# Early-fusion image-text transformer layer with a capacity-limited expert feed-forward

A Trainium2 kernel in raw Bass, and a series of changes to it. Each change is traced through the code, then its result is given.

The first phase walks pairs of batch elements: SP loads images and text, PE embeds patches, forms queries, keys and values and runs the attention heads, ACT takes exponentials, DVE multiplies by the bias table and Pool does the norms' power steps. PE's attention stream runs NG steps, each for two heads of one batch element and called a head below, with two slots per step, into which it puts pieces of the former pair's second MLP matmul and router and of the next pair's patch embedding. Most PE results pass through two PSUM banks, G[0] and G[1], whose order of use is fixed in ORDER. The semaphores filled and evacuated count fills and evacuations per bank, and wait_free makes PE wait until every earlier entry of a bank has been evacuated. A second phase selects rows for each expert, gathers them, applies the expert's two matmuls and scatters the results.

## The inputs

The reference program's inputs, by name, type and shape:

~~~text
x: float32 [64, 3, 224, 224]
txt: float32 [64, 32, 256]
L0_tok_W1: float32 [768, 256]
L0_tok_b1: float32 [256]
L0_tok_W2: float32 [256, 256]
L0_tok_b2: float32 [256]
L0_attn_ln1_w: float32 [256]
L0_attn_Wq: float32 [256, 256]
L0_attn_Wk: float32 [256, 256]
L0_attn_Wv: float32 [256, 256]
L0_attn_rel_bias: float32 [32, 16]
L0_attn_scale: float32 [16]
L0_attn_Wo: float32 [256, 256]
L0_attn_ln2_w: float32 [256]
L0_attn_W1: float32 [256, 1024]
L0_attn_W2: float32 [1024, 256]
L0_ffn_Wr: float32 [256, 8]
L0_ffn_W1: float32 [8, 256, 1024]
L0_ffn_b1: float32 [8, 1024]
L0_ffn_W2: float32 [8, 1024, 256]
L0_ffn_b2: float32 [8, 256]
~~~

## The kernel

This version passes the check below. Parts that the changes do not touch are left out, as marked.

~~~python
import concourse.bass as bass
from concourse import mybir
from contextlib import ExitStack
import numpy as np
def relative_bucket_runs(distances, buckets, max_distance):
    exact = buckets // 2
    n = np.arange(1, distances, dtype=np.int32)
    large = exact + (np.log(n.astype(np.float32) / np.float32(exact))
                     / np.float32(np.log(max_distance / exact)) * np.float32(buckets - exact)).astype(np.int32)
    bucket = np.where(n < exact, n, np.minimum(large, buckets - 1))
    runs = []
    for d, k in zip(n.tolist(), bucket.tolist()):
        if runs and runs[-1][2] == k:
            runs[-1][1] += 1
        else:
            runs.append([d, 1, k])
    return runs
class Chain:
    def __init__(self, eng, sem, wait_apart):
        self.wait_apart = wait_apart
        self.eng, self.sem, self.base, self.n, self.loops = eng, sem, 0, 0, []
    def step(self, ins, apart=False):
        ins.then_inc(self.sem, 1)
        self.n += 1
        value = self.base + self.n
        if apart and not isinstance(value, int):
            value = self.eng.snap(self.eng.to_reg(value))
            self.wait_apart()
        self.eng.wait_ge(self.sem, value)
    def enter(self, trip, steps):
        self.loops.append((self.base, self.n, steps))
        self.base, self.n = trip * steps + (self.base + self.n), 0
    def leave(self, trips):
        base, n, steps = self.loops.pop()
        assert self.n == steps, (self.n, steps)
        self.base, self.n = base, n + trips * steps
def early_fusion_kernel(nc, x, txt, tok_W1, tok_b1, tok_W2, tok_b2, ln1_w, Wq, Wk, Wv, rel_bias, scale, Wo,
                        ln2_w, W1, W2, Wr, fW1, fb1, fW2, fb2, out):
    F32, BF16, F16, I32, U32 = mybir.dt.float32, mybir.dt.bfloat16, mybir.dt.float16, mybir.dt.int32, mybir.dt.uint32
    ALU, ACT, AX = mybir.AluOpType, mybir.ActivationFunctionType, mybir.AxisListType
    B, C, IMG, _ = x.shape
    TXT, D = txt.shape[1], txt.shape[2]
    PS = 16
    GP = IMG // PS
    NP_ = GP * GP
    S = NP_ + TXT
    T = S // 2
    LASTP = NP_ - T
    N = B * S
    PAIRS = B // 2
    NT = 4
    W = NT * T
    NTILES = N // T
    H = scale.shape[0]
    HD = D // H
    HV = HD + 1
    HP = 64
    NBUCK = rel_bias.shape[0]
    KC = D // 128
    HID = W1.shape[1]
    MC = HID // 128
    NE = Wr.shape[1]
    CAP = max(4, -(-2 * N // NE))
    GROUPS = CAP // W
    SLOTC = CAP // T
    R = 128 // NE
    GT = NTILES // R
    SEG = GT * T
    KROW = C * PS
    HALF = PS // 2
    QW = S + T
    XW = D + NE
    LN_EPS, RMS_EPS = 1e-5, 1e-6
    LT = NTILES // GROUPS
    SAFE = 75.0
    assert CAP == GROUPS * W and T <= 128 and LASTP > 0 and NTILES == R * GT and SLOTC == 32
    xd = nc.dram_tensor("xn_rows", (N, XW), F32)
    zrow_d = nc.dram_tensor("bias_by_distance", (H, T, 2 * S - 1 + T), F32)
    mrow_d = nc.dram_tensor("bias_row_maximum", (H, S), F32)
    out_rows = out.rearrange("b s d -> (b s) d")
    ctx = ExitStack()
    with ctx:
        def sb(name, shape, dt=F32, stack=ctx):
            return stack.enter_context(nc.sbuf_tensor(name, shape, dt))
        def sem(name):
            return ctx.enter_context(nc.semaphore(name))
        logits = sb("logits", [T, NTILES, NE])
        ident = sb("ident", [128, 128])
        group_ones = sb("group_ones", [128, 128])
        earlier_ones = sb("earlier_ones", [128, 128])
        diff = sb("diff", [128, 128], I32)
        difff = sb("difff", [128, 128])
        neg_half = sb("neg_half", [T, 128])
        ln_eps = sb("ln_eps", [T, 128])
        rms_eps = sb("rms_eps", [T, 128])
        tok_p = sb("tok_p", [T, 1])
        tok_pi = sb("tok_pi", [T, 1], I32)
        diff_low = sb("diff_low", [128, 128], I32)
        iota_i = sb("iota_i", [T, 128], I32)
        iota_b = sb("iota_b", [T, 128], BF16)
        first_col = sb("first_col", [T, T])
        fb1c = sb("fb1c", [128, NE, MC])
        p1 = ExitStack()
        def s1(name, shape, dt=F32):
            return sb(name, shape, dt, p1)
        w1t = s1("w1t", [2 * KROW, HALF, D])
        w2t = s1("w2t", [128, KC, D])
        b1t = s1("b1t", [128, KC])
        b2t = s1("b2t", [T, D])
        wqkv = s1("wqkv", [128, KC, 3 * D])
        wo = s1("wo", [128, KC, D])
        w1m = s1("w1m", [128, KC, HID])
        w2m = s1("w2m", [128, MC, D])
        wr = s1("wr", [128, KC, NE])
        lnw = s1("lnw", [128, 2, KC])
        relb = s1("relb", [H, NBUCK])
        sc_col = s1("sc_col", [H, 1])
        zrow = s1("zrow", [H, 2 * S - 1])
        mrow = s1("mrow", [H, S])
        bias_t = s1("bias_t", [T, H, QW])
        sc_bc = s1("sc_bc", [T, H])
        sc_q = s1("sc_q", [T, NT, H])
        shift = s1("shift", [T, 2, H])
        img = [s1(f"img{b}", [2 * KROW, GP * IMG]) for b in range(2)]
        hid = s1("hid", [128, KC, 2 * NP_])
        h0 = s1("h0", [T, NT, D])
        xa = s1("xa", [T, NT, D])
        xs = s1("xs", [T, NT, D])
        xsT = s1("xsT", [128, KC, W])
        qkraw = s1("qkraw", [T, NT, 2 * D])
        sqb = s1("sqb", [T, 2 * D])
        logitsT = sqb[0:NE, 0:W]
        ss = s1("ss", [T, NT, 2 * H])
        rn = s1("rn", [T, NT, 2 * H])
# ... lines 135 to 159 left out
        def s2(name, shape, dt=F32):
            return sb(name, shape, dt)
        score = s2("score", [T, NTILES, NE])
        by_group = s2("by_group", [T, GT, R * NE])
# ... lines 164 to 195 left out
        def pb(name, shape):
            return ctx.enter_context(nc.psum_tensor(name, shape, F32))
        G = [pb(f"G{k}", [128, 512]) for k in range(2)]
        SC = [pb(f"SC{k}", [128, 2, 512]) for k in range(2)]
        Y = [pb(f"Y{k}", [128, 512]) for k in range(2)]
# ... lines 201 to 233 left out
        QKV = [("qk", 0), ("qk", 1), ("qk", 2), ("qk", 3), ("v", 0), ("v", 1)]
        BANKED = {
# ... lines 236 to 238 left out
            "after": ([("yT", 1), ("wo", 0), ("y2T", 0)], [("yT", 0), ("wo", 1), ("y2T", 1)]),
            "router": [("x2T", 0), ("x2T", 1), ("rtT", 0), ("rt", 0)],
        }
        EARLY = 3
        w1_blocks = lambda k, lo, hi: [("w1", m) for m in range(lo, hi) if m % 2 == k]
        body = (
            [("tok2", 0)] + BANKED["after"][0] + w1_blocks(0, 0, EARLY) + BANKED["front"][0] + BANKED["qkv"][0]
            + w1_blocks(0, EARLY, MC) + [("w2", 0), ("w2", 1)] + BANKED["router"],
            [("yT", 0), ("tok2", 1)] + BANKED["after"][1][1:] + w1_blocks(1, 0, EARLY) + BANKED["front"][1]
            + w1_blocks(1, EARLY, EARLY + 1) + BANKED["qkv"][1] + w1_blocks(1, EARLY + 1, MC) + BANKED["qkT"],
        )
        ORDER = {
            "first": ([("tok1", 0), ("tok2", 0)] + BANKED["front"][0] + BANKED["qkv"][0] + [("next", 1)],
                      [("tok1", 1), ("tok2", 1)] + BANKED["front"][1] + BANKED["qkv"][1] + BANKED["qkT"] + [("next", 0)]),
            "body": (body[0] + [("next", 1)], body[1] + [("next", 0)]),
            "final": body,
            "last": (BANKED["after"][0] + w1_blocks(0, 0, MC) + [("w2", 0), ("w2", 1)] + BANKED["router"],
                     BANKED["after"][1] + w1_blocks(1, 0, MC)),
        }
# ... lines 258 to 267 left out
            def bank(self, *key):
                return 0 if key in self.order[0] else 1
            def count(self, *key):
                k = self.bank(*key)
                return self.base[k] + (self.order[k].index(key) + 1)
            def wait_filled(self, eng, *key):
                eng.wait_ge(filled[self.bank(*key)], self.count(*key))
            def wait_evacuated(self, eng, *key):
                eng.wait_ge(evacuated[self.bank(*key)], self.count(*key))
            def wait_free(self, eng, *key):
                k = self.bank(*key)
                n = self.order[k].index(key)
                if self.kind != "first" or n >= 1:
                    eng.wait_ge(evacuated[k], self.base[k] + n)
            def g(self, *key):
                return G[self.bank(*key)]
        pe = nc.tensor
        NG = H
        def pe_block(part, key, ins):
            ins.then_inc(filled[part.bank(*key)], 1)
        def pe_transposes(part, key, src):
            part.wait_free(pe, *key)
            for t in range(NT):
                last = pe.transpose(part.g(*key)[:, t * T:(t + 1) * T], src(t), ident[0:T, 0:T])
            pe_block(part, key, last)
        def pe_tok1(part, key, steps, j):
            m = key[1]
            if steps[0] == 0:
                if m == 0:
                    for b in range(2):
                        pe.wait_ge(img_in[b], 16 * 2 * C * (j + 1))
                part.wait_free(pe, *key)
            for step_ in steps:
                b, q = step_ // HALF, step_ % HALF
                last = pe.matmul(part.g(*key)[:, b * NP_:(b + 1) * NP_], w1t[:, q, m * 128:(m + 1) * 128],
                                 img[b][:, q:q + PS * (NP_ - 1) + 1:PS], start=q == 0, stop=q == HALF - 1)
            if steps[-1] == 2 * HALF - 1:
                pe_block(part, key, last)
        def pe_tok2(part, j, b):
# ... lines 307 to 314 left out
            for half in range(2):
                n = T if half == 0 else LASTP
                at = b * NP_ + half * T
                for m in range(KC):
                    last = pe.matmul(part.g("tok2", b)[0:n, half * D:(half + 1) * D], hid[:, m, at:at + n],
                                     w2t[:, m, :], start=m == 0, stop=m == KC - 1)
            pe_block(part, ("tok2", b), last)
        def pe_xsT(part, j):
            pe.wait_ge(xs_done, j + 1)
            for c in range(KC):
                pe_transposes(part, ("xsT", c), lambda t: xs[:, t, c * 128:(c + 1) * 128])
# ... lines 326 to 342 left out
        def pe_qkT(part, j, c):
            if c == 0:
                pe.wait_ge(qk_normed, j + 1)
                pe.wait_ge(qk_copied, j + 1)
            key = ("qkT", c)
            part.wait_free(pe, *key)
            dst = part.g(*key)[:, 0:W].bitcast(F16)
            for s in range(2):
                for t in range(NT):
                    h = s * H + 2 * c
                    last = pe.transpose(dst[:, s * W + t * T:s * W + (t + 1) * T],
                                        qkp[:, t, h:h + 2, :].rearrange("p h d -> p (h d)"), ident_h[:, :])
            pe_block(part, key, last)
        def pe_scores(part, j, g, first):
            b, pair = g // (H // 2), g % (H // 2)
            if b == 0:
                part.wait_evacuated(pe, "qkT", pair)
            if not (first and g < 2):
                pe.wait_ge(exp_done, NG * j + (g - 1))
            for hh in range(2):
                lo = HP * hh
                rows = slice(lo, lo + HP)
                o = b * S
                dst = SC[g % 2]
                pe.matmul(dst[0:T, hh, 0:S], qkT[rows, pair, 1, o:o + T], qkT[rows, pair, 0, o:o + S],
                          start=True, stop=True)
                last = pe.matmul(dst[0:T, hh, S:QW], qkT[rows, pair, 1, o + T:o + S], qkT[rows, pair, 0, o + T:o + S],
                                 start=True, stop=True)
            last.then_inc(scores_done, 1)
        def pe_pv(part, j, g, hh, first):
# ... lines 373 to 376 left out
            if h == 0:
                if not (first and b == 0):
                    pe.wait_ge(y_normed, 2 * j + b)
                pe.matmul(Y[0][0:T, 0:H * HV], first_col[:, :], v1[:, 2 * b + 1, :, :].rearrange("p h d -> p (h d)"),
                          start=True, stop=False, skip_group_check=True)
            cols = slice(h * HV, (h + 1) * HV)
            pe.matmul(Y[1][0:T, cols], pm[g % 2][:, hh, T:S], v1[:, 2 * b, h, :],
                      start=h == 0, stop=False, skip_group_check=True)
            pe.matmul(Y[1][0:T, cols], pm[g % 2][:, hh, S:QW], v1[:, 2 * b + 1, h, :],
                      start=False, stop=h == H - 1, skip_group_check=True)
            last = pe.matmul(Y[0][0:T, cols], pm[g % 2][:, hh, 0:T], v1[:, 2 * b, h, :],
                             start=False, stop=h == H - 1, skip_group_check=True)
            if hh == 1:
                last.then_inc(pv_done, 1)
        def pe_w1(part, m):
            if m == 0:
                for c in range(KC):
                    part.wait_evacuated(pe, "y2T", c)
            part.wait_free(pe, "w1", m)
            for c in range(KC):
                last = pe.matmul(part.g("w1", m)[:, 0:W], w1m[:, c, m * 128:(m + 1) * 128], yT[:, c, :],
                                 start=c == 0, stop=c == KC - 1)
            pe_block(part, ("w1", m), last)
        def pe_w2(part, pieces):
            for n in pieces:
                b, t = n // 8, n // 4
                if n == 0:
                    for m in range(MC - 2, MC):
                        part.wait_evacuated(pe, "w1", m)
                if n % 8 == 0:
                    part.wait_free(pe, "w2", b)
                at = (t % 2) * D
                for m in range(2 * (n % 4), 2 * (n % 4) + 2):
                    last = pe.matmul(part.g("w2", b)[0:T, at:at + D], hT[:, m, t * T:(t + 1) * T], w2m[:, m, :],
                                     start=m == 0, stop=m == MC - 1)
                if n % 8 == 7:
                    pe_block(part, ("w2", b), last)
        SLOTS = {n: [] for n in range(2 * NG)}
        for n, slot in enumerate((0, 1, 3, 4, 5, 6, 7, 8, 9, 10)):
            SLOTS[slot].append(("w2", range(6 + n, 7 + n)))
        for slot, work in ((20, ("x2T", 0)), (21, ("x2T", 1)), (22, ("rtT", 0)), (23, ("rtT", 1)), (25, ("rt", 0))):
            SLOTS[slot].append(work)
        for m, steps in ((0, {11: 2, 12: 1, 13: 2, 14: 2, 15: 1, 16: 3, 17: 1, 18: 2, 19: 1, 24: 1}),
                         (1, {26: 3, 27: 3, 28: 3, 29: 3, 30: 2, 31: 2})):
            at = 0
            for slot, n in steps.items():
                SLOTS[slot].append(("next", m, range(at, at + n)))
                at += n
            assert at == 2 * HALF
        def pe_slot(part, j, slot):
            for work in SLOTS[slot]:
                if work[0] == "next" and part.kind != "final":
                    pe_tok1(part, ("next", work[1]), work[2], j + 1)
                elif part.kind != "first":
                    if work[0] == "w2":
                        pe_w2(part, work[1])
                    elif work[0] == "x2T":
                        pe_x2T(part, j - 1, work[1])
                    elif work[0] == "rtT":
                        pe_rtT(part, work[1])
                    elif work[0] == "rt":
                        pe_rt(part)
        def pe_attention(part, j):
            first = part.kind == "first"
            w2 = (lambda lo: None) if first else (lambda lo: pe_w2(part, range(lo, lo + 2)))
            w2(0)
            pe_qkT(part, j, 0)
            w2(2)
            pe_qkT(part, j, 1)
            pe_scores(part, j, 0, first)
            w2(4)
            pe_scores(part, j, 1, first)
            pe_qkT(part, j, 2)
            for g in range(NG):
                pe_slot(part, j, 2 * g)
                if g + 2 < NG:
                    pe_scores(part, j, g + 2, first)
                if g + 3 < H // 2:
                    pe_qkT(part, j, g + 3)
                pe_pv(part, j, g, 0, first)
                pe_slot(part, j, 2 * g + 1)
                pe_pv(part, j, g, 1, first)
        def pe_yT(part, j):
            pe.wait_ge(y_normed, 2 * (j + 1))
            for c in range(KC):
                pe_transposes(part, ("yT", c), lambda t: yn[:, t, c * 128:(c + 1) * 128])
        def pe_wo(part, j):
            for c in range(KC):
                part.wait_evacuated(pe, "yT", c)
            for b in range(2):
                part.wait_free(pe, "wo", b)
                for half in range(2):
                    t = 2 * b + half
                    for c in range(KC):
                        last = pe.matmul(part.g("wo", b)[0:T, half * D:(half + 1) * D], yT[:, c, t * T:(t + 1) * T],
                                         wo[:, c, :], start=c == 0, stop=c == KC - 1)
                pe_block(part, ("wo", b), last)
        def pe_y2T(part, j):
            for b in range(2):
                part.wait_evacuated(pe, "wo", b)
            for c in range(KC):
                pe_transposes(part, ("y2T", c), lambda t: y2[:, t, c * 128:(c + 1) * 128])
        def pe_x2T(part, j, c):
            if c == 0:
                pe.wait_ge(xn2_done, j + 2)
            pe_transposes(part, ("x2T", c), lambda t: xn2[:, t, c * 128:(c + 1) * 128])
        def pe_rtT(part, c):
            part.wait_evacuated(pe, "x2T", c)
            if c == 0:
                part.wait_free(pe, "rtT", 0)
            last = pe.matmul(part.g("rtT", 0)[0:NE, 0:W], wr[:, c, :], xsT[:, c, :], start=c == 0, stop=c == KC - 1)
            if c == KC - 1:
                pe_block(part, ("rtT", 0), last)
        def pe_rt(part):
            copied = part.count("rtT", 0)
            if not isinstance(copied, int):
                copied = pe.snap(pe.to_reg(copied))
                wait_apart(pe)
            pe.wait_ge(evacuated[part.bank("rtT", 0)], copied)
            for t in range(NT):
                last = pe.transpose(part.g("rt", 0)[0:T, t * NE:(t + 1) * NE], logitsT[:, t * T:(t + 1) * T],
                                    ident[0:NE, 0:NE])
            pe_block(part, ("rt", 0), last)
        G2 = [G[0], G[1], SC[0][:, 0, :], SC[0][:, 1, :]]
        BLK = {**{("w1", m): m for m in range(MC)}, ("w2", 0): MC, ("xT", 0): MC + 1, ("xT", 1): MC + 2,
               ("w2", 1): MC + 3}
        NBLK = len(BLK)
        assert NBLK % 4 == 0
        def bank2(key):
            return (2 + BLK[key]) % 4
        def count2(n, key):
            return n * (NBLK // 4) + ((2 + BLK[key]) // 4 + 1)
        def wait_evacuated2(eng, n, key):
            eng.wait_ge(evacuated2[bank2(key)], count2(n, key) + 1)
        def wait_free2(eng, n, key):
            eng.wait_ge(evacuated2[bank2(key)], n * (NBLK // 4) + ((2 + BLK[key]) // 4 + 1))
        def wait_apart(eng):
            eng.wait_ge(pool_consts, 6)
        block = ctx.enter_context(nc.Block())
        @block.sync
        def _(sp):
            for half in range(2):
                for c in range(C):
                    src = tok_W1[c * PS * PS:(c + 1) * PS * PS, :].rearrange("(y x) d -> y x d", x=PS)
                    lo = half * KROW + c * PS
                    sp.dma_start(w1t[lo:lo + PS, :, :], src[:, half * HALF:(half + 1) * HALF, :]).then_inc(tok_in, 16)
            def load_images(j):
                for b in range(2):
                    for half in range(2):
                        for c in range(C):
                            lo = half * KROW + c * PS
                            src = x[2 * j + b] if isinstance(j, int) else x[bass.ds(2 * j + b, 1)].rearrange("o c y x -> (o c) y x")
                            src = src[c].rearrange("(g r) x -> r g x", r=PS)
                            n = IMG - half * HALF
                            dst = img[b][lo:lo + PS, :].rearrange("p (g x) -> p g x", x=IMG)
                            sp.dma_start(dst[:, :, 0:n], src[:, :, half * HALF:]).then_inc(img_in[b], 16)
            def load_text(j):
                if not (isinstance(j, int) and j == 0):
                    sp.wait_ge(h0_kept, j)
                    sp.wait_ge(xa_done, j)
                src = txt[2 * j:2 * j + 2] if isinstance(j, int) else txt[bass.ds(2 * j, 2)]
                sp.dma_start(h0[LASTP:T, 1:NT:2, :], src.rearrange("b s d -> s b d")).then_inc(text_in, 16)
            def store_h1(part, j):
                part.wait_evacuated(sp, "w2", 1)
                dst = out_rows[bass.ds(j * W, W)] if not isinstance(j, int) else out_rows[j * W:(j + 1) * W]
                sp.dma_start(dst.rearrange("(t p) d -> p t d", p=T), hy[:, :, :]).then_inc(h1_stored, 16)
            def store_xn2(j):
                sp.wait_ge(xn2_done, j + 2)
                dst = xd[bass.ds(j * W, W), 0:D] if not isinstance(j, int) else xd[j * W:(j + 1) * W, 0:D]
                sp.dma_start(dst.rearrange("(t p) d -> p t d", p=T), xn2[:, :, :]).then_inc(xn2_stored, 16)
            load_images(0)
            sp.dma_start(w2t[:, :, :], tok_W2.rearrange("(c p) n -> p c n", p=128)).then_inc(tok_in, 16)
            sp.dma_start(b2t[:, :], tok_b2.partition_broadcast(T)).then_inc(tok_in, 16)
            load_text(0)
            for k, src in enumerate((Wq, Wk, Wv)):
                sp.dma_start(wqkv[:, :, k * D:(k + 1) * D], src.rearrange("(c p) n -> p c n", p=128)).then_inc(qkv_in, 16)
            sp.wait_ge(zrow_ready, 1)
# ... lines 554 to 572 left out
            load_text(1)
            first.wait_filled(sp, "next", 1)
            load_images(2)
            with sp.Fori(1, PAIRS - 2) as i:
# ... lines 577 to 579 left out
                store_xn2(i - 1)
                part.wait_filled(sp, "next", 1)
                load_images(i + 2)
            load_text(PAIRS - 1)
# ... lines 584 to 593 left out
            for e in range(2, NE):
                n = (e - 2) * GROUPS + GROUPS - 1
                sp.wait_ge(filled2[bank2(("w2", 1))], count2(n, ("w2", 1)))
                sp.dma_start(we1[e % 2][:, :, :], fW1[e].rearrange("(c p) n -> p c n", p=128)).then_inc(expert_in[e % 2], 16)
                sp.dma_start(we2[e % 2][:, :, :], fW2[e].rearrange("(c p) n -> p c n", p=128)).then_inc(expert_in[e % 2], 16)
# ... lines 599 to 602 left out
        def _(eng):
# ... lines 604 to 606 left out
            for m in range(KC):
                pe_tok1(part, ("tok1", m), range(2 * HALF), 0)
            for b in range(2):
                pe_tok2(part, 0, b)
# ... lines 611 to 663 left out
            def clear_list():
                pe.matmul(Y[0][0:T, 0:2 * SLOTC], zero_w[:, :], iota_b[:, 0:2 * SLOTC],
                          start=True, stop=False, skip_group_check=True)
            def list_part(k, n):
                pe.wait_ge(onehot_ready, n + 1)
                for t in range(LT):
                    last = pe.matmul(Y[0][0:T, 0:2 * SLOTC], oh_b[k][:, t, :],
                                     oh_a[k][:, t, :, :].rearrange("p a b -> p (a b)"),
                                     start=False, stop=False, skip_group_check=True)
                last.then_inc(onehot_used, 1)
            def row_transposes(k, banks):
                for c in range(KC):
                    for t in range(NT):
                        last = pe.transpose(G2[banks[c]][:, t * T:(t + 1) * T], xg[k][:, t, c * 128:(c + 1) * 128],
                                            ident[0:T, 0:T])
                    last.then_inc(filled2[banks[c]], 1)
            def w1_block(eb, n, m):
                key = ("w1", m)
                wait_free2(pe, n, key)
                for c in range(KC):
                    last = pe.matmul(G2[bank2(key)][:, 0:W], we1[eb][:, c, m * 128:(m + 1) * 128], xgT[:, c, :],
                                     start=c == 0, stop=c == KC - 1)
                last.then_inc(filled2[bank2(key)], 1)
            def group(eb, half_n, k):
# ... lines 688 to 695 left out
                for b in range(2):
                    if b == 1:
# ... lines 698 to 700 left out
                        row_transposes(1 - k, [bank2(("xT", c)) for c in range(KC)])
                    key = ("w2", b)
                    wait_free2(pe, n, key)
                    for half in range(2):
# ... lines 705 to 730 left out
        def act_evacuate(part, key, dst, cols=W):
            part.wait_filled(act, *key)
            act.copy(dst, part.g(*key)[0:dst.shape[0], 0:cols]).then_inc(evacuated[part.bank(*key)], 1)
        @block.scalar
        def _(eng):
# ... lines 736 to 744 left out
            def qkT_evacuate(eng, part, c):
                part.wait_filled(eng, "qkT", c)
                eng.copy(qkT[:, c, :, :].rearrange("p s w -> p (s w)"),
                         part.g("qkT", c)[:, 0:W].bitcast(F16)).then_inc(evacuated[part.bank("qkT", c)], 1)
            def silu(part, key):
                part.wait_filled(act, *key)
                act.activation(hid[:, key[1], :], part.g(*key)[:, 0:2 * NP_], ACT.Silu,
                               bias=b1t[:, key[1]:key[1] + 1]).then_inc(evacuated[part.bank(*key)], 1)
            def xs_transposed(part):
                for c in range(KC):
                    act_evacuate(part, ("xsT", c), xsT[:, c, :])
            def queries_keys(part, j):
                if part.kind != "first":
                    act.wait_ge(qk_normed, j)
                for t in range(NT):
                    act_evacuate(part, ("qk", t), qkraw[:, t, :], 2 * D)
                for b in range(2):
                    part.wait_filled(act, "v", b)
                    src = part.g("v", b)[0:T, :].rearrange("p (t h d) -> p t h d", t=2, d=HD)
                    act.copy(v1[:, 2 * b:2 * b + 2, :, 0:HD], src).then_inc(evacuated[part.bank("v", b)], 1)
            def high_parts(j, tiles):
                for t in tiles:
                    act.wait_ge(qk_scaled, NT * j + (t + 1))
                    src = qkraw[:, t, :].rearrange("p (h d) -> p h d", d=HD)
                    act.copy(qkp[:, t, :, 0:HD], src).then_inc(qk_high, 1)
            def exps(part, j):
                first = part.kind == "first"
                qkT_evacuate(act, part, 0)
                for g in range(NG):
                    act.wait_ge(scores_done, NG * j + (g + 1))
                    if not (first and g < 2):
                        act.wait_ge(probs_done, NG * j + (g - 1))
                    act.activation(p0[g % 2][:, :, :], SC[g % 2][0:T, :, 0:QW], ACT.Exp).then_inc(exp_done, 1)
                    if g % 2 == 0 and g + 2 < H // 2:
                        qkT_evacuate(act, part, g + 2)
                    if not first and 11 <= g < 11 + KC:
                        x2_transposed(part, g - 11)
                if part.kind != "final":
                    for m in range(KC):
                        silu(part, ("next", m))
            def squares(part):
                for b in range(2):
                    part.wait_evacuated(act, "wo", b)
                    for half in range(2):
                        t = 2 * b + half
                        last = act.activation(junk[:, t, :], y2[:, t, :], ACT.Square, scale=D ** -0.5,
                                              accum_out=ss2[:, t:t + 1])
                last.then_inc(y2_sums, 1)
            def y2_transposed(part):
                for c in range(KC):
                    act_evacuate(part, ("y2T", c), yT[:, c, :])
            def relu(part, ms):
                for m in ms:
                    part.wait_filled(act, "w1", m)
                    act.activation(hT[:, m, :], part.g("w1", m)[:, 0:W], ACT.Relu).then_inc(evacuated[part.bank("w1", m)], 1)
            def yT_evacuate(part):
                for c in range(KC):
                    act_evacuate(part, ("yT", c), yT[:, c, :])
            def x2_transposed(part, c):
                act_evacuate(part, ("x2T", c), xsT[:, c, :])
            act.wait_ge(consts_in, 16 * (6 + NE))
            part = Part("first", 0)
            for m in range(KC):
                silu(part, ("tok1", m))
            xs_transposed(part)
            queries_keys(part, 0)
            high_parts(0, range(NT))
            act.wait_ge(table_diff, 1)
            act.activation(bias_t[:, :, :], bias_t[:, :, :], ACT.Exp).then_inc(table_exp, 1)
# ... lines 814 to 836 left out
            for c in range(KC):
                x2_transposed(part, c)
            act.wait_ge(shifted, 1)
            act.activation(score[:, :, :], score[:, :, :], ACT.Exp).then_inc(exps_done, 1)
# ... lines 841 to 856 left out
        def _(eng):
# ... lines 858 to 907 left out
            def evacuate(part, key, dst, cols=W):
                part.wait_filled(dve, *key)
                dve.tensor_copy(dst, part.g(*key)[0:dst.shape[0], 0:cols]).then_inc(evacuated[part.bank(*key)], 1)
# ... lines 911 to 917 left out
            def front_a(part, j, first):
                if not first:
                    dve.wait_ge(h0_kept, j)
                for b in range(2):
# ... lines 922 to 942 left out
            def qk_norm(part, j):
                def sums(t):
                    part.wait_evacuated(dve, "qk", t)
                    step(dve.tensor_tensor(sqb[:, :], qkraw[:, t, :], qkraw[:, t, :], ALU.mult))
                    return dve.reduce_sum(ss[:, t, :], sqb[:, :].rearrange("p (h d) -> p h d", d=HD), AX.X)
# ... lines 948 to 963 left out
                for t in range(NT):
                    dve.wait_ge(qk_high, NT * j + (t + 1))
                    for s, at in ((0, HD), (H, 2 * HD)):
                        src = qkraw[:, t, s * HD:(s + H) * HD].rearrange("p (h d) -> p h d", d=HD)
                        dve.tensor_tensor(qkp[:, t, s:s + H, at:at + HD], src, qkp[:, t, s:s + H, 0:HD], ALU.subtract)
                    last = dve.tensor_copy(qkp[:, t, H:2 * H, HD:2 * HD], qkp[:, t, H:2 * H, 0:HD])
                last.then_inc(qk_normed, 1)
            def qkT_evacuate(part, c):
                part.wait_filled(dve, "qkT", c)
                dve.tensor_copy(qkT[:, c, :, :].rearrange("p s w -> p (s w)"),
                                part.g("qkT", c)[:, 0:W].bitcast(F16)).then_inc(evacuated[part.bank("qkT", c)], 1)
            def normalise_outputs(j, b):
                dve.wait_ge(pv_done, NG * j + (NG // 2) * (b + 1))
                for half in range(2):
                    y = Y[half][0:T, 0:H * HV].rearrange("p (h d) -> p h d", d=HV)
                    last = dve.reciprocal(yrec[:, half, :], y[:, :, HD])
                step(last)
                for half in range(2):
                    y = Y[half][0:T, 0:H * HV].rearrange("p (h d) -> p h d", d=HV)
                    dst = yn[:, 2 * b + half, :].rearrange("p (h d) -> p h d", d=HD)
                    last = dve.tensor_tensor(dst, y[:, :, 0:HD],
                                             yrec[:, half, :].unsqueeze(2).to_broadcast([T, H, HD]), ALU.mult)
                last.then_inc(y_normed, 1)
            def relu(part, ms):
                for m in ms:
                    part.wait_filled(dve, "w1", m)
                    dve.tensor_scalar(hT[:, m, :], part.g("w1", m)[:, 0:W], 0.0, None,
                                      ALU.max).then_inc(evacuated[part.bank("w1", m)], 1)
            def mlp_out(part, j, b):
                dve.wait_ge(r2_done, j + 1)
                dve.wait_ge(hy_done, 2 * (j + 1))
                part.wait_filled(dve, "w2", b)
                for half in range(2):
                    t = 2 * b + half
                    last = dve.scalar_tensor_tensor(hy[:, t, :], part.g("w2", b)[0:T, half * D:(half + 1) * D],
                                                    r2[:, t:t + 1], hy[:, t, :], ALU.mult, ALU.add)
                last.then_inc(evacuated[part.bank("w2", b)], 1)
                if b == 1:
                    part.wait_evacuated(dve, "w2", b)
                    stats(hy, mv2, ln2_stats)
            def second_norm(part, j):
                dve.wait_ge(ln2_scales, j + 1)
                dve.wait_ge(xn2_stored, 16 * (j + 1))
                for t in range(NT):
                    last = dve.tensor_scalar(xn2[:, t, :], hy[:, t, :], mv2[:, t, 0:1], rstd2[:, t:t + 1],
                                             ALU.subtract, ALU.mult)
                last.then_inc(xn2_done, 1)
            def router_transposed(part):
                evacuate(part, ("rtT", 0), logitsT)
            def router_out(part, j):
                part.wait_filled(dve, "rt", 0)
                at = NT * j
                dst = logits[:, at:at + NT, :] if isinstance(j, int) else logits[:, bass.ds(at, NT), :]
                dve.tensor_copy(dst, part.g("rt", 0)[0:T, 0:NT * NE].rearrange(
                    "p (t e) -> p t e", e=NE)).then_inc(evacuated[part.bank("rt", 0)], 1)
            def tail(part, j):
                for b in range(2):
                    part.wait_filled(dve, "wo", b)
                    dve.tensor_tensor(y2[:, 2 * b:2 * b + 2, :], part.g("wo", b)[0:T, :].rearrange("p (t d) -> p t d", d=D),
                                      xa[:, 2 * b:2 * b + 2, :], ALU.add).then_inc(evacuated[part.bank("wo", b)], 1)
            def masked_probs(part, j):
                first = part.kind == "first"
                qkT_evacuate(part, 1)
                for g in range(NG):
                    pair = g % (H // 2)
                    dve.wait_ge(exp_done, NG * j + (g + 1))
                    if not (first and g < 2):
                        dve.wait_ge(pv_done, NG * j + (g - 1))
                    dve.tensor_tensor(pm[g % 2][:, :, :], p0[g % 2][:, :, :], bias_t[:, 2 * pair:2 * pair + 2, :],
                                      ALU.mult).then_inc(probs_done, 1)
                    if g % 2 == 0 and g + 3 < H // 2:
                        qkT_evacuate(part, g + 3)
                    if g == NG // 2:
                        normalise_outputs(j, 0)
                    if not first and g == 1:
                        mlp_out(part, j - 1, 0)
                    if not first and g == 6:
                        mlp_out(part, j - 1, 1)
                    if not first and g == 8:
                        second_norm(part, j - 1)
                    if not first and g == 12:
                        router_transposed(part)
                    if not first and g == 13:
                        router_out(part, j - 1)
                normalise_outputs(j, 1)
            part = Part("first", 0)
            front_a(part, 0, True)
            front_b(part, 0)
            qk_norm(part, 0)
            bias_table()
            masked_probs(part, 0)
            def iteration(part, i):
                front_a(part, i, False)
                tail(part, i - 1)
                front_b(part, i)
                qk_norm(part, i)
                masked_probs(part, i)
            with eng.Fori(1, PAIRS - 1) as i:
                chain.enter(i - 1, 25)
                iteration(Part("body", i), i)
            chain.leave(PAIRS - 2)
            iteration(Part("final", PAIRS - 1), PAIRS - 1)
            j = PAIRS - 1
            part = Part("last", PAIRS)
            tail(part, j)
            relu(part, range(4, MC))
            mlp_out(part, j, 0)
            mlp_out(part, j, 1)
            second_norm(part, j)
            router_transposed(part)
            router_out(part, j)
            part.wait_evacuated(dve, "rt", 0)
            dve.wait_ge(h1_stored, 16 * (PAIRS + 1))
            dve.wait_ge(xn2_stored, 16 * (PAIRS + 1))
            dve.reduce_max(smax[:, :], logits[:, :, :], AX.X).then_inc(phase2_init, 1)
# ... lines 1079 to 1150 left out
            def close_list(e):
                dve.wait_ge(onehot_used, (e + 1) * GROUPS)
                step(dve.tensor_scalar(idx_t[:, :], Y[0][0:T, SLOTC:2 * SLOTC], float(T), None, ALU.mult))
                dst = idx_all[:, bass.ds(e * SLOTC, SLOTC)]
                dve.tensor_tensor(dst, idx_t[:, :], Y[0][0:T, 0:SLOTC], ALU.add).then_inc(list_done, 1)
# ... lines 1156 to 1161 left out
            def group(e, half_n, k, q, last_of_expert):
# ... lines 1163 to 1166 left out
                for b in range(2):
                    key = ("w2", b)
                    dve.wait_ge(filled2[bank2(key)], count2(n, key))
                    bias = fb2b[:, :, :].rearrange("p e d -> p (e d)")[:, bass.ds(e * D, D)]
# ... lines 1171 to 1196 left out
        def _(eng):
# ... lines 1198 to 1215 left out
            def rsqrt(dst, src, n):
                return pool.tensor_tensor(dst, src, neg_half[0:T, 0:n], ALU.pow)
# ... lines 1218 to 1233 left out
            def keep_h0(j):
                pool.tensor_copy(h0_copy[:, :, :], h0[:, :, :]).then_inc(h0_kept, 1)
            def second_rms(j):
                pool.wait_ge(y2_sums, j + 1)
                step(pool.tensor_tensor(ss2[:, :], ss2[:, :], rms_eps[:, 0:NT], ALU.add))
                rsqrt(r2[:, :], ss2[:, :], NT).then_inc(r2_done, 1)
            def second_norm(j):
                pool.wait_ge(ln2_stats, j + 1)
                step(pool.tensor_tensor(rstd2[:, :], mv2[:, :, 1], ln_eps[:, 0:NT], ALU.add))
                rsqrt(rstd2[:, :], rstd2[:, :], NT).then_inc(ln2_scales, 1)
            def high_parts_again(j):
                for t in range(NT):
                    scaled = NT * j + (t + 1)
                    if not isinstance(scaled, int):
                        scaled = pool.snap(pool.to_reg(scaled))
                        wait_apart(pool)
# ... lines 1250 to 1271 left out
            def gather(n, k):
                step(pool.tensor_copy(idx_cur[k][:, :], idx_all[:, bass.ds(n * NT, NT)]), apart=True)
                for t in range(NT):
                    pool.indirect_dma_start(
                        out=xg[k][:, t, :], out_offset=None, in_=xd[:, :],
                        in_offset=bass.IndirectOffsetOnAxis(ap=idx_cur[k][:, t:t + 1], axis=0)).then_inc(gathered[k], 16)
# ... lines 1278 to 1288 left out
            def group(half_n, k):
                n = half_n * 2 + k
                pool.wait_ge(contrib_done, n + 1)
                before = (half_n + k) * (16 * NT)
                if not isinstance(before, int) or before:
                    pool.wait_ge(scattered[1 - k], before)
                gather(n + 1, 1 - k)
                scatter(n, k)
            def expert(e, first):
                if not first:
                    former = pool.snap(pool.to_reg(e * (GROUPS // 2 * 16 * NT)))
                    wait_apart(pool)
# ... lines 1301 to 1328 left out
_INS = ['x', 'txt', 'L0_tok_W1', 'L0_tok_b1', 'L0_tok_W2', 'L0_tok_b2', 'L0_attn_ln1_w', 'L0_attn_Wq', 'L0_attn_Wk',
        'L0_attn_Wv', 'L0_attn_rel_bias', 'L0_attn_scale', 'L0_attn_Wo', 'L0_attn_ln2_w', 'L0_attn_W1', 'L0_attn_W2',
        'L0_ffn_Wr', 'L0_ffn_W1', 'L0_ffn_b1', 'L0_ffn_W2', 'L0_ffn_b2']
_OUTS = [((64, 228, 256), 'float32')]
def kernel(**inputs):
# ... lines 1334 to 1339 left out
    for name in _INS:
        a = _np.ascontiguousarray(inputs[name])
        arrays[f"in_{name}_dram"] = a
        args.append(nc.dram_tensor(f"in_{name}_dram", a.shape, _mybir.dt.from_np(a.dtype), kind="ExternalInput").ap())
    for i, (shape, dtype) in enumerate(_OUTS):
        dt = _mybir.dt.from_np(_np.dtype(dtype))
        args.append(nc.dram_tensor(f"out_{i}_dram", shape, dt, kind="ExternalOutput").ap())
# ... lines 1347 to 1350 left out
~~~

## The check

Each version is built for the chip and then run in the instruction-level simulator with its race detector on. The run must end, and the outputs must be finite and agree with the reference within bounds. A version can fail by a data race (a PSUM bank conflict among them), a semaphore race, a deadlock, NaN or inf, wrong values, a read of memory that it has not written, or a refusal by the build. The simulator fills memory that was never written with NaN and refuses most reads of bytes that still belong to an earlier tile.

## Change 1, to the kernel above

~~~diff
--- before.py
+++ after.py
@@ -412,17 +412,17 @@
                 if n % 8 == 7:
                     pe_block(part, ("w2", b), last)
         SLOTS = {n: [] for n in range(2 * NG)}
-        for n, slot in enumerate((0, 1, 3, 4, 5, 6, 7, 8, 9, 10)):
-            SLOTS[slot].append(("w2", range(6 + n, 7 + n)))
-        for slot, work in ((20, ("x2T", 0)), (21, ("x2T", 1)), (22, ("rtT", 0)), (23, ("rtT", 1)), (25, ("rt", 0))):
+        for n, slot in enumerate((1, 2, 3, 4, 5, 6, 7, 9)):
+            SLOTS[slot].append(("w2", range(8 + n, 9 + n)))
+        for slot, work in ((18, ("x2T", 0)), (19, ("x2T", 1)), (20, ("rtT", 0)), (21, ("rtT", 1)), (23, ("rt", 0))):
             SLOTS[slot].append(work)
-        for m, steps in ((0, {11: 2, 12: 1, 13: 2, 14: 2, 15: 1, 16: 3, 17: 1, 18: 2, 19: 1, 24: 1}),
-                         (1, {26: 3, 27: 3, 28: 3, 29: 3, 30: 2, 31: 2})):
-            at = 0
-            for slot, n in steps.items():
-                SLOTS[slot].append(("next", m, range(at, at + n)))
-                at += n
-            assert at == 2 * HALF
+        at = 0
+        for slot, n in ((10, 2), (11, 1), (12, 2), (13, 1), (14, 2), (15, 1), (16, 2), (17, 1), (22, 2), (23, 2)):
+            SLOTS[slot].append(("next", 0, range(at, at + n)))
+            at += n
+        assert at == 2 * HALF
+        for n in range(8):
+            SLOTS[24 + n].append(("next", 1, range(2 * n, 2 * n + 2)))
         def pe_slot(part, j, slot):
             for work in SLOTS[slot]:
                 if work[0] == "next" and part.kind != "final":
@@ -447,6 +447,7 @@
             w2(4)
             pe_scores(part, j, 1, first)
             pe_qkT(part, j, 2)
+            w2(6)
             for g in range(NG):
                 pe_slot(part, j, 2 * g)
                 if g + 2 < NG:
~~~

The change issues ("w2", 0)'s last two pieces before the head loop, moves the x2T, rtT and rt slots two earlier, and redistributes the remaining w2 and next work. Two things are to be checked: whether pe_rtT's waits at slot 20 need only x2_transposed calls whose exps have their scores already issued, and whether ("w2", 1)'s first piece at slot 1 can rely on mlp_out freeing the bank.

Iteration g of pe_attention runs `pe_slot(part, j, 2 * g)`, then `pe_scores(part, j, g + 2, first)`, then the first PV and slot 2g+1. Slot 20 opens iteration 10, after head 11's scores and before head 12's. There pe_rtT calls `part.wait_free(pe, "rtT", 0)`, which asks evacuated[0] for `self.base[k] + n`, n being the index of ("rtT", 0) in its bank. ("x2T", 1) stands directly before it, so its evacuation is included.

ACT makes that evacuation. `11 <= g < 11 + KC`, with KC 2, puts x2_transposed(part, 1) behind the exp of head 12, and that exp waits for scores_done of NG*j + 13, which only head 12's scores supply. The Trainium skill's PSUM page gives PE matmuls program order and ACT a strict FIFO. PE holds those scores behind slot 20 and ACT holds the evacuation behind the exp, so neither moves.

Piece 8 at slot 1 waits for ("w2", 0). Its eight pieces precede the loop, and mlp_out at head 1 stands behind no exp of this pair after exp 1, whose scores also precede the loop. The circle at slot 20 closes in the first loop pass.

Verdict: it deadlocks.

Result: the version deadlocked.

~~~text
DeadlockException: Deadlock detected!
simulate(): machine quiescent with 10 timeline(s) still parked — deadlock:
  Core 0: PE waits for ACT, ACT waits for PE.
  The program has branches, so an instruction said to be still to come may never run.
  Core 0: PE is stuck at I-1180 (Matmult, kernel.py:488): evacuated0 (Sem116) is 22 and must be >= 23. ACT I-2652 (TensorCopy, kernel.py:734) adds 1 on each pass of its loop, and ACT is stuck in that loop at I-2841; 49 more instructions would add to it.
  Core 0: ACT is stuck at I-2841 (EventSemaphore, just before kernel.py:778): scores_done (Sem125) is 28 and must be >= 29. PE I-888 (Matmult, kernel.py:369) adds 1 on each pass of its loop, and PE is stuck in that loop at I-1180; 31 more instructions would add to it.
[cut]
~~~

## Change 2, to the kernel above

~~~diff
--- before.py
+++ after.py
@@ -412,17 +412,17 @@
                 if n % 8 == 7:
                     pe_block(part, ("w2", b), last)
         SLOTS = {n: [] for n in range(2 * NG)}
-        for n, slot in enumerate((0, 1, 3, 4, 5, 6, 7, 8, 9, 10)):
-            SLOTS[slot].append(("w2", range(6 + n, 7 + n)))
-        for slot, work in ((20, ("x2T", 0)), (21, ("x2T", 1)), (22, ("rtT", 0)), (23, ("rtT", 1)), (25, ("rt", 0))):
+        for n, slot in enumerate((1, 2, 3, 4, 5, 6, 7, 9)):
+            SLOTS[slot].append(("w2", range(8 + n, 9 + n)))
+        for slot, work in ((18, ("x2T", 0)), (19, ("x2T", 1)), (20, ("rtT", 0)), (21, ("rtT", 1)), (23, ("rt", 0))):
             SLOTS[slot].append(work)
-        for m, steps in ((0, {11: 2, 12: 1, 13: 2, 14: 2, 15: 1, 16: 3, 17: 1, 18: 2, 19: 1, 24: 1}),
-                         (1, {26: 3, 27: 3, 28: 3, 29: 3, 30: 2, 31: 2})):
-            at = 0
-            for slot, n in steps.items():
-                SLOTS[slot].append(("next", m, range(at, at + n)))
-                at += n
-            assert at == 2 * HALF
+        at = 0
+        for slot, n in ((10, 2), (11, 1), (12, 2), (13, 1), (14, 2), (15, 1), (16, 2), (17, 1), (22, 2), (23, 2)):
+            SLOTS[slot].append(("next", 0, range(at, at + n)))
+            at += n
+        assert at == 2 * HALF
+        for n in range(8):
+            SLOTS[24 + n].append(("next", 1, range(2 * n, 2 * n + 2)))
         def pe_slot(part, j, slot):
             for work in SLOTS[slot]:
                 if work[0] == "next" and part.kind != "final":
@@ -447,6 +447,7 @@
             w2(4)
             pe_scores(part, j, 1, first)
             pe_qkT(part, j, 2)
+            w2(6)
             for g in range(NG):
                 pe_slot(part, j, 2 * g)
                 if g + 2 < NG:
@@ -777,8 +778,8 @@
                     act.activation(p0[g % 2][:, :, :], SC[g % 2][0:T, :, 0:QW], ACT.Exp).then_inc(exp_done, 1)
                     if g % 2 == 0 and g + 2 < H // 2:
                         qkT_evacuate(act, part, g + 2)
-                    if not first and 11 <= g < 11 + KC:
-                        x2_transposed(part, g - 11)
+                    if not first and 10 <= g < 10 + KC:
+                        x2_transposed(part, g - 10)
                 if part.kind != "final":
                     for m in range(KC):
                         silu(part, ("next", m))
~~~

The change moves w2, router and next work to other PE slots, most of it earlier, and makes exps call x2_transposed one head sooner. Two things are to be checked: whether each x2T evacuation needed at slots 19 and 20 depends only on scores issued before those slots, and whether the G bank order in ORDER still matches PE's issue order for w2, x2T, rtT, rt and next.

x2_transposed now follows exps 10 and 11. Head 10's scores are issued in iteration 8, and head 11's in iteration 9 between slots 18 and 19. Slot 18 needs xn2_done from second_norm at DVE's head 8. Slot 19's wait_free asks for ("x2T", 0), evacuated behind exp 10. Slot 20's asks for ("x2T", 1), evacuated behind exp 11, whose other wait, probs_done of NG*j + 10, is head 9's product. No wait here reaches head 12's scores, which stand behind slot 20.

Bank 0's body order ends w2 0, w2 1, x2T 0, x2T 1, rtT, rt, next 1. PE issues pieces 0 to 7 before the loop, 8 to 15 at slots 1 to 9, then slots 18, 19, 20–21, 23 and 24–31, so in bank 0 no entry starts inside another. In bank 1 the last qkT comes in iteration 4, and next 0 starts at slot 10 with 16 steps in all.

The DVE evacuations these slots need also arrive. Slot 1 needs head 1, slot 23 needs head 12 and slot 24 needs head 13. Their scores were issued before the loop and in iterations 10 and 11, and the PVs that the products of heads 12 and 13 wait for, up to heads 10 and 11, also precede slots 23 and 24.

Verdict: it passes the check.

Result: the version passed the check.

## Change 3, to the kernel above

~~~diff
--- before.py
+++ after.py
@@ -777,8 +777,8 @@
                     act.activation(p0[g % 2][:, :, :], SC[g % 2][0:T, :, 0:QW], ACT.Exp).then_inc(exp_done, 1)
                     if g % 2 == 0 and g + 2 < H // 2:
                         qkT_evacuate(act, part, g + 2)
-                    if not first and 11 <= g < 11 + KC:
-                        x2_transposed(part, g - 11)
+                    if not first and 10 <= g < 10 + KC:
+                        x2_transposed(part, g - 10)
                 if part.kind != "final":
                     for m in range(KC):
                         silu(part, ("next", m))
~~~

The change makes exps call x2_transposed after heads 10 and 11 instead of 11 and 12, with the PE slots unchanged. Two things are to be checked: whether PE can reach the ("x2T", c) transposes at slots 20 and 21 without an exp_done that ACT signals only after those evacuations, and whether xn2_done from second_norm at head 8 can arrive while ACT waits at head 10.

The transposes stay at slots 20 and 21, in iteration 10 on either side of head 12's scores. ACT waits for ("x2T", 0) behind exp 10. To reach slot 20, PE has passed head 11's scores, which ask exp_done for NG*j + 10, that is exp 9, and the PVs of head 9, which read products made from exp 9. Behind exp 11, whose scores came in iteration 9, ACT waits for ("x2T", 1). Before slot 21 PE passes head 12's scores, which ask for exp 10, and the first PV of head 10. Slot 21's wait_free asks for ("x2T", 0), already evacuated behind exp 10. Neither transpose needs an exp that ACT holds back.

second_norm stands in DVE's head 8, whose product needs exp 8. `normalise_outputs(j, 0)` before it needs PVs 0 to 7, all issued by iteration 7. second_norm's ln2_scales comes from Pool after ln2_stats, signalled by mlp_out at head 6, for which ("w2", 1) is filled at slot 10. No step of that chain waits for an exp after 8, so xn2_done arrives while ACT stands behind exp 10.

Verdict: it passes the check.

Result: the version passed the check.
